# A change to a kernel

A Trainium2 kernel in raw Bass. Each change is traced through the code before it is run; then its result is given, and at the end why.

## The inputs

From the reference program:

~~~python
kernel_name = 'mk_cond_resid_d2_seqx_r4_969e3c'
~~~

The reference program's inputs, by name, type and shape:

~~~text
x: float32 [2, 1024, 256]
fside_Bx8_0: float32 [2, 8]
condB_sharedgateprob: float32 [2]
itok_B_0_2: int32 [2]
L0_cond_Wg: float32 [8, 256, 1024]
L0_cond_Wu: float32 [8, 256, 1024]
L0_cond_Wd: float32 [8, 1024, 256]
L0_cond_Sg: float32 [256, 1024]
L0_cond_Su: float32 [256, 1024]
L0_cond_Sd: float32 [1024, 256]
L1_cond_W1: float32 [256, 64]
L1_cond_b1: float32 [64]
L1_cond_v: float32 [64]
~~~

## The kernel

This version passes the check below. Parts that the changes do not touch are left out, as marked.

~~~python
import itertools
from contextlib import ExitStack
from math import prod
import concourse.bass as bass
from concourse import mybir
F32 = mybir.dt.float32
F32R = mybir.dt.float32r
I32 = mybir.dt.int32
ALU = mybir.AluOpType
ACT = mybir.ActivationFunctionType
AX_X = mybir.AxisListType.X
P = 128
# ... lines 13 to 16 left out
NP = 7
def cond_resid_kernel(nc, x, fside, shared_gate, prompt_type, Wg, Wu, Wd, Sg, Su, Sd, W1, b1, v, out):
    B, S, D = x.shape
    E, _, F = Wg.shape
    A = W1.shape[1]
    KD = D // P
    NT = S // BANK
# ... lines 24 to 26 left out
    PAIR = 2
    LAG = 2
    HB = LAG + 1
    WR = 3
    DR = 3
    DN = 8
    RAWS = 2
# ... lines 34 to 42 left out
    NU = len(uses)
# ... lines 44 to 50 left out
    round_at = {n - WR: n for n in range(WR, NU)}
    x_dram = x.rearrange("b (h j p) d -> b h p j d", p=P, j=PIECE)
    out_dram = out.rearrange("b (h j p) d -> b h p j d", p=P, j=PIECE)
    with ExitStack() as ctx:
# ... lines 55 to 86 left out
        w0_parts = place("w0_parts", [P, 2, NP - 2, P], F32R, l1_at[1])
# ... lines 88 to 95 left out
        raw = place("raw", [P, RAWS, 8, PAIR * P], F32, work_at)
# ... lines 97 to 134 left out
        zero = sb("zero", [P, 1])
        warm = sb("warm", [P, 1])
        ident = sb("ident", [P, P])
        before = sb("before", [P, P])
        after = sb("after", [P, P])
# ... lines 140 to 211 left out
        wq_kept = nc.dram_tensor("wq_kept", [NU, P, 2, NP, P], F32, kind="Internal").ap()
# ... lines 213 to 216 left out
        e_ps = bank("e_ps")
        v_both = banks("v_both", 2)
# ... lines 219 to 230 left out
        xT_done = sem("xT_done")
        xT_copied = sem("xT_copied")
        xT_own = sem("xT_own")
        s_done = [sem(f"s_done{b}") for b in range(B)]
        w0_stored = sem("w0_stored")
        xs_hi_done = [sem(f"xs_hi_done{b}") for b in range(B)]
        xs_split = [sem(f"xs_split{b}") for b in range(B)]
        staged_g = [sem(f"staged_g{s}") for s in range(RAWS)]
        staged_u = [sem(f"staged_u{s}") for s in range(RAWS)]
# ... lines 240 to 246 left out
        t_step = sem("t_step")
        gu0_hi_done = sem("gu0_hi_done")
        gu0_split = sem("gu0_split")
        gu1_hi_done = sem("gu1_hi_done")
        gu1_split = sem("gu1_split")
        gu_hi_done = sem("gu_hi_done")
        gu_split = sem("gu_split")
# ... lines 254 to 258 left out
        p_done = {q: sem(f"p{q}_done") for q in range(1, NP + 1)}
        seeded = sem("seeded")
# ... lines 261 to 359 left out
        def weights(i):
            return wq[:, i % WR, 0], wq[:, i % WR, 1]
# ... lines 362 to 365 left out
        UP0 = [w[:, 0:2, :] for w in weights(2)]
# ... lines 367 to 370 left out
        LAST = [[g_ps[:], v_ps[0]], [acc[0][1], e_ps[:]]]
        ATT = [[e_ps[:]], [acc[1][1][:, 0:BANK // 2], acc[1][0][:, 0:BANK // 2]]]
# ... lines 373 to 383 left out
            return c_hi[q][p % len(c_hi[q])][:], c_lo[q][p % len(c_lo[q])][:]
        CONST_STEPS = 6 + 6 + 12 + 4 + 6 + 6 + 2 + B * (6 + 6 + 3)
        SQ = {5: 0, 7: 1, 6: 2, 3: 3}
        X1_AT = 20
# ... lines 388 to 393 stand in the diff
            return s_tmp[SQ[q]][:]
        def x_source(b, q):
            if q in SQ:
                return sum_of(b, q)
# ... lines 398 to 402 left out
        def load_w(queue, m, w, tiles, rows, sem):
            e, f = uses[m * PAIR]
            n = len(tiles)
            s, at, cols = m % RAWS, tiles[0] * P, slice((f + tiles[0]) * P, (f + tiles[0] + n) * P)
            queue.dma_start(raw[:, s, rows, at:at + n * P],
                            w[e % E][:, cols].rearrange("(k p) f -> p k f", p=P)).then_inc(sem, 16)
        def load_gu(queue, m):
            g, u = (Wg, Wu) if uses[m * PAIR][0] < E else ([Sg], [Su])
            load_w(queue, m, g, range(PAIR), slice(1, 3), staged_g[m % RAWS])
            load_w(queue, m, u, range(PAIR), slice(0, 4, 3), staged_u[m % RAWS])
        MOVES = list(itertools.product(range(KD), range(P // CUT), range(P // CUT)))
        def move_x1(queue, b, n):
            k, a, c = MOVES[n]
            cols = slice(k * P + a * CUT, k * P + (a + 1) * CUT)
# ... lines 417 to 425 left out
        def load_x_cut(queue, k, a):
            rows = slice(a * CUT, (a + 1) * CUT)
# ... lines 428 to 430 left out
        def _(sp):
# ... lines 432 to 434 left out
            load_w(sp, 0, Wg, (1,), slice(1, 3), staged_g[0])
            load_w(sp, 0, Wu, (1,), slice(0, 4, 3), staged_u[0])
            for i in range(NJ // PIECE):
                sp.wait_ge(x_loaded[i], 16)
            load_gu(sp, 1)
            sp.dma_start(probs[:], fside.unsqueeze(0).broadcast_to([P, B, E])).then_inc(gates_loaded, 16)
            sp.dma_start(sg[:], shared_gate.unsqueeze(0).broadcast_to([P, B])).then_inc(gates_loaded, 16)
            load_d(sp, 0)
            load_d(sp, 1)
            sp.dma_start(ptype_i[:], prompt_type.unsqueeze(0).broadcast_to([P, B])).then_inc(l1_loaded, 16)
            sp.dma_start(W1_sb[:], W1.rearrange("(k p) a -> p k a", p=P)).then_inc(l1_loaded, 16)
            for t in range(NT):
                sp.dma_start(b1_sb[t * A:(t + 1) * A, :], b1.unsqueeze(1)).then_inc(l1_loaded, 16)
                sp.dma_start(v_sb[t * A:(t + 1) * A, t:t + 1], v.unsqueeze(1)).then_inc(l1_loaded, 16)
# ... lines 449 to 453 left out
            for n in range(NU):
                m = n // PAIR + RAWS
                if n == 0:
                    sp.wait_ge(gu0_split, 1)
# ... lines 458 to 470 stand in the diff
                        load_x_cut(sp, k, n - 4)
                if n % PAIR == 0 and n // PAIR >= KEEP:
                    keep_d(n // PAIR - KEEP)
            def fetch_d(p):
# ... lines 475 to 482 left out
            for n in range(NU):
# ... lines 484 to 489 left out
                if n == 0:
                    sp.wait_ge(w0_stored, 16)
                sp.dma_start(wq[:, i % WR].bitcast(F32), wq_kept[n]).then_inc(wq_fetched[i % WR], 16)
# ... lines 493 to 508 left out
        def _(pool):
# ... lines 510 to 515 left out
            def t_made(ins):
                t_steps[0] += 1
                ins.then_inc(t_step, 1)
                pool.wait_ge(t_step, t_steps[0])
            nc.gpsimd.memset(zero[:], 0.0).then_inc(ones_ready, 1)
# ... lines 521 to 524 left out
            def split(src, hi, lo, n, hi_done, hi_count, lo_done):
                nc.gpsimd.tensor_tensor(hi, src, zero[:, 0:1].unsqueeze(2).broadcast_to([P, n, P]),
                                        ALU.add).then_inc(hi_done, 1)
                pool.wait_ge(hi_done, hi_count)
                nc.gpsimd.tensor_tensor(lo, src, hi.bitcast(F32), ALU.subtract).then_inc(lo_done, 1)
            def combine(s, cols):
                w = raw[:, s, :, cols]
                n = cols.stop - cols.start
                t_made(nc.gpsimd.tensor_tensor(w[:, 4:6, :], w[:, 1:4:2, :],
                                               w[:, 0:1, :].broadcast_to([P, 2, n]), ALU.subtract))
                t_made(nc.gpsimd.tensor_tensor(w[:, 6, :], w[:, 3, :], w[:, 4, :], ALU.add))
                t_made(nc.gpsimd.tensor_tensor(w[:, 7, :], w[:, 2, :], w[:, 6, :], ALU.subtract))
            def split_d(n):
                if n == 0:
                    pool.wait_ge(staged_d[0], 16)
                own = slice(n * KD, (n + 1) * KD)
                hi, lo = wd[:, 0, 0, own, :], wd[:, 0, 1, own, :]
                nc.gpsimd.tensor_tensor(hi, raw_d[0][:, own, :], zero[:, 0:1].unsqueeze(2).broadcast_to([P, KD, P]),
                                        ALU.add).then_inc(d_hi_done, 1)
                pool.wait_ge(d_hi_done, n + 1)
                nc.gpsimd.tensor_tensor(lo, raw_d[0][:, own, :], hi.bitcast(F32), ALU.subtract).then_inc(d_split, 1)
            def rest_d(k):
                own = slice(0, PAIR * KD)
                pool.wait_ge(d_hi_done, PAIR + k)
                nc.gpsimd.tensor_tensor(wd[:, k % DR, 1, own, :], raw_d[k % RAWD][:, own, :],
                                        wd[:, k % DR, 0, own, :].bitcast(F32), ALU.subtract).then_inc(d_split, PAIR)
            td_steps = [0]
            def sums_d(k):
# ... lines 553 to 557 left out
                td_made(nc.gpsimd.tensor_tensor(w[:, 4:6, :], w[:, 1:4:2, :], w[:, 0:2, :], ALU.subtract))
                td_made(nc.gpsimd.tensor_tensor(w[:, 6, :], w[:, 3, :], w[:, 4, :], ALU.subtract))
                td_made(nc.gpsimd.tensor_tensor(w[:, 7, :], w[:, 2, :], w[:, 6, :], ALU.subtract))
            def rest_td(k):
                pool.wait_ge(td_hi_done, k + 1)
# ... lines 563 to 583 stand in the diff
                                                  pattern=[[sign, P]], channel_multiplier=-sign))
                const(nc.gpsimd.iota(lane_i[:], pattern=[[0, 1]], base=0, channel_multiplier=1))
                const(nc.gpsimd.iota(to_i[:], pattern=[[1, NJ]], base=0, channel_multiplier=0))
                const(nc.gpsimd.tensor_copy(lane[:], lane_i[:]))
                const(nc.gpsimd.tensor_copy(to[:], to_i[:]))
            def lanes():
                for at in LANES[1:]:
                    const(nc.gpsimd.tensor_scalar(lane[at:at + LANE, :], lane[at:at + LANE, :], -float(at), None, ALU.add))
# ... lines 592 to 594 left out
            def lane_parts():
                for k in range(3):
                    const(nc.gpsimd.tensor_tensor(lane[:], lane[:], lane_at[:, k:k + 1], ALU.subtract))
            def lane_signs():
                const(nc.gpsimd.tensor_scalar(first_lane[:], lane_at[:, 0:1], -1.0 / NJ, 1.0, ALU.mult, ALU.add))
                for low, sign, k in ((low_sum, sum_sign, 0), (low_carry, carry_sign, 1)):
                    const(nc.gpsimd.tensor_scalar(low[:], lane_at[:, k:k + 1], lane_at[:, k + 1:k + 2], 1.0 / NJ,
                                                  ALU.subtract, ALU.mult))
                    const(nc.gpsimd.tensor_scalar(sign[:], low[:], -2.0, 1.0, ALU.mult, ALU.add))
# ... lines 604 to 620 left out
            def biases():
                for flag, w in ((f_before, w_before), (f_after, w_after), (f_self, w_self)):
                    const(nc.gpsimd.tensor_scalar(flag[:], w[:], 1.0, -NEG_INF, ALU.subtract, ALU.mult))
                const(nc.gpsimd.tensor_tensor(cnt_slope[:], w_before[:], w_after[:], ALU.subtract))
                const(nc.gpsimd.tensor_scalar(cnt_rest[:], w_after[:], float(S - 1), None, ALU.mult))
                const(nc.gpsimd.tensor_tensor(cnt_rest[:], cnt_rest[:], w_self[:], ALU.add))
            def mask_of(b):
                one = slice(b, b + 1)
                const(nc.gpsimd.tensor_scalar(cnt[:, b, :], pos[:], cnt_slope[:, one], cnt_rest[:, one],
                                              ALU.mult, ALU.add))
                const(nc.gpsimd.tensor_scalar(mask[:, b, :], ident[:], w_self[:, one], None, ALU.mult))
                const(nc.gpsimd.tensor_scalar(mask_part[:], before[:], w_before[:, one], None, ALU.mult))
                const(nc.gpsimd.tensor_tensor(mask[:, b, :], mask[:, b, :], mask_part[:], ALU.add))
            def mask_after(b):
                const(nc.gpsimd.tensor_scalar(mask_part[:], after[:], w_after[:, b:b + 1], None, ALU.mult))
                const(nc.gpsimd.tensor_tensor(mask[:, b, :], mask[:, b, :], mask_part[:], ALU.add))
            def block_masks(b):
                one = slice(b, b + 1)
                for m, one_way, other_way in ((blk_mask, blk_before, blk_after), (blk_mask_to, blk_after, blk_before)):
                    const(nc.gpsimd.tensor_scalar(m[:, b, :], one_way[:], w_before[:, one], None, ALU.mult))
                    const(nc.gpsimd.tensor_scalar(blk_part[:], other_way[:], w_after[:, one], None, ALU.mult))
                    const(nc.gpsimd.tensor_tensor(m[:, b, :], m[:, b, :], blk_part[:], ALU.add))
            def mask_ends(b):
                for m in (mask[:, b, :], blk_mask[:, b, :], blk_mask_to[:, b, :]):
                    const(nc.gpsimd.tensor_scalar(m, m, 1.0, -NEG_INF, ALU.subtract, ALU.mult))
            def wide_mask():
                const(nc.gpsimd.tensor_copy(ident_r[:], ident[:]))
                const(nc.gpsimd.tensor_tensor(mask_wide[:], mask[:, 1, :].unsqueeze(1).broadcast_to([P, BANK // P, P]),
                                              zero[:, 0:1].unsqueeze(2).broadcast_to([P, BANK // P, P]), ALU.add))
            def make_gates():
                pool.wait_ge(gates_loaded, 2 * 16)
                nc.gpsimd.tensor_scalar(sg_rest[:], sg[:], -1.0, 1.0, ALU.mult, ALU.add).then_inc(gate_step, 1)
                nc.gpsimd.tensor_copy(gates[:, :, E:NEXP], sg[:].unsqueeze(2)).then_inc(gate_step, 1)
# ... lines 654 to 668 stand in the diff
                if n % PAIR == 0:
                    if k >= 1:
                        rest_d(k)
                    if k >= 1:
                        rest_td(k - 1)
# ... lines 674 to 680 left out
            def rest_carry(b, n):
                half = slice(n * BANK, (n + 1) * BANK)
                pool.wait_ge(carry_exp, b * NJ + (n + 1) * BANK // P)
                nc.gpsimd.tensor_tensor(carry_low[b][:], carry[b][:, half], low_carry[:, 0:1].broadcast_to([P, BANK]),
# ... lines 685 to 687 left out
                nc.gpsimd.tensor_tensor(carry_r[b][:, half], carry_low[b][:], carry_r[b][:, half].bitcast(F32),
                                        ALU.add).then_inc(carry_done, 1)
            def sums_h(p):
# ... lines 691 to 696 left out
                nc.gpsimd.tensor_tensor(s3[:], a_own[:], a21[p % 2][:], ALU.subtract).then_inc(sum_made["s3"], 1)
                pool.wait_ge(sum_made["s3"], p + 1)
                pool.wait_ge(h_done[1], i + 2)
                nc.gpsimd.tensor_tensor(a21[p % 2][:], a21[p % 2][:], a_own[:], ALU.add).then_inc(sum_made["s1"], 1)
                pool.wait_ge(c_split["s3"], p + 1)
                nc.gpsimd.tensor_tensor(s3[:], a_own[:], s3[:], ALU.subtract).then_inc(sum_made["s2"], 1)
# ... lines 703 to 705 left out
                nc.gpsimd.tensor_tensor(a12[:], a12[:], s3[:], ALU.subtract).then_inc(sum_made["s4"], 1)
            def join():
                joins = [0]
                def joined_to(d, t, src):
                    dst = xT[:, 1, d, t * BANK:(t + 1) * BANK]
                    joins[0] += 1
                    nc.gpsimd.tensor_tensor(dst, dst, src, ALU.add).then_inc(joined, 1)
# ... lines 713 to 720 left out
            def split_x1(n, part):
                two = slice(n * JB, (n + 1) * JB)
                if part == 0:
                    nc.gpsimd.tensor_tensor(x1_hi[:, two, :], x1[0][:, two, :],
                                            zero[:, 0:1].unsqueeze(2).broadcast_to([P, JB, XA]),
                                            ALU.add).then_inc(x1_rounded, 1)
                else:
                    pool.wait_ge(x1_rounded, n + 1 - NB // 2)
                    nc.gpsimd.tensor_tensor(x1_lo[:, two, :], x1[0][:, two, :], x1_hi[:, two, :].bitcast(F32),
                                            ALU.subtract).then_inc(x1_split, 1)
# ... lines 731 to 781 left out
            nc.gpsimd.tensor_tensor(pick[:], blk_pick[rows, :].unsqueeze(2).broadcast_to([2 * LANE, NJ, P]),
                                    zero[rows, 0:1].unsqueeze(2).broadcast_to([2 * LANE, NJ, P]),
                                    ALU.add).then_inc(pick_made, 1)
# ... lines 785 to 787 left out
            nc.gpsimd.tensor_tensor(prob_lo[:, half, :], probT[0][:, half, :], prob_hi[:, half, :].bitcast(F32),
                                    ALU.subtract).then_inc(prob_split, 1)
# ... lines 790 to 795 left out
            two = slice(blocks.start, blocks.stop)
            nc.gpsimd.tensor_tensor(x2[:, b, two, :], x2[:, b, two, :], x1[b][:, two, 0:D], ALU.add).then_inc(x1_added, 1)
        @block.scalar
        def _(act):
            load_x(act, 1)
            load_w(act, 0, Wg, (0,), slice(1, 3), first_g)
            load_w(act, 0, Wu, (0,), slice(0, 4, 3), first_u)
            act.wait_ge(ones_ready, 2)
            nc.scalar.activation(warm[:], zero[:], ACT.Silu).then_inc(warm_done, 1)
            def copy_xT(b, *blocks):
                for t, k in blocks:
                    act.wait_ge(xT_done, (b * NT + t) * KD + k + 1)
                    nc.scalar.activation(xT[:, b, k, t * BANK:(t + 1) * BANK], acc[k][t][:],
                                         ACT.Copy).then_inc(xT_copied, 1)
            def round_x(b, q):
                if (b, q) == (1, ROUNDED[1][0]):
                    act.wait_ge(w0_stored, 16)
                if q in SQ:
                    act.wait_ge(s_done[b], SQ[q] + 1)
                elif b == 0:
                    act.wait_ge(xT_done, BLOCK[q][0] * KD + BLOCK[q][1] + 1)
                else:
# ... lines 818 to 824 stand in the diff
                    act.wait_ge(p_done[3], n - WR + 1)
                    act.wait_ge(wq_stored[n % WR], n // WR * 16)
                s, j = n // PAIR % RAWS, n % PAIR
                part = slice(2 if n == 1 else 0, NP)
                nc.scalar.activation(weights(n)[0][:, part, :], raw[:, s, 1 + part.start:8, j * P:(j + 1) * P],
                                     ACT.Copy).then_inc(gu_hi_done, 1)
            def round_d(k):
# ... lines 832 to 835 left out
                own = slice(0, PAIR * KD)
# ... lines 837 to 840 left out
                                     ACT.Copy).then_inc(td_hi_done, 1)
            def seed(i):
                act.wait_ge(p_done[1], i + 1)
                if i >= NU + 2:
                    act.wait_ge(h_done[0], i - 1)
                elif i >= 2:
                    act.wait_ge(h_split[0], i - 1)
                elif i == 1:
                    act.wait_ge(xs_split[0], ROUNDED[0].index(5) + 1)
                nc.scalar.activation(v_ps[i % 2][:], g_ps[:], ACT.Copy).then_inc(seeded, 1)
            def gate_first(i):
                act.wait_ge(p_done[2], i + 1)
                if i >= 2:
                    act.wait_ge(h_done[0], i - 1)
                nc.scalar.activation(silu0[:, i % 2, :], g_ps[:], ACT.Silu).then_inc(silu0_done, 1)
            def keep_p7(i):
                act.wait_ge(p_done[7], i + 1)
                if i > 1:
                    act.wait_ge(up1_done, i - 1)
                nc.scalar.activation(p7_sb[:], e_ps[:], ACT.Copy).then_inc(p7_copied, 1)
            def keep_v(i):
                act.wait_ge(p_done[6], i + 1)
                if i > 1:
                    act.wait_ge(gate1_done, i - 1)
                nc.scalar.activation(v_part[:], v_ps[i % 2][:], ACT.Copy).then_inc(v_copied, 1)
            def gate_second(i):
                if i == 0:
                    act.wait_ge(p_done[4], 1)
                else:
                    act.wait_ge(gate1_done, i)
                    act.wait_ge(h_done[1], i)
                nc.scalar.activation(silu1[:], gate1[:] if i else e_ps[:], ACT.Silu).then_inc(silu1_done, 1)
            def round_h(t, i):
                act.wait_ge(h_done[t], i + 1)
                if i >= HB:
                    act.wait_ge(down_done[t], i - HB + 1)
                nc.scalar.activation(h_hi[t][:, i % HB, :], h_of(t, i), ACT.Copy).then_inc(h_hi_done[t], 1)
            def round_c(q, p):
                hi = home(q, p)[0]
# ... lines 880 to 904 left out
                nc.scalar.activation(hi, src[:], ACT.Copy).then_inc(c_hi_done[q], 1)
# ... lines 906 to 912 left out
            def copy_col(b):
                act.wait_ge(col_done, b + 1)
                nc.scalar.activation(score_col[:, b, :].rearrange("p (n j) -> p n j", j=NJ),
                                     COL.unsqueeze(1).broadcast_to([P, P // NJ, NJ]), ACT.Copy).then_inc(col_ready, 1)
# ... lines 917 to 977 left out
            round_x(0, 1)
            round_x(0, 2)
            act.wait_ge(xT_done, KD + 1)
            nc.scalar.activation(X21[0], acc[0][1][:], ACT.Copy).then_inc(xs_hi_done[0], 1)
            act.wait_ge(xs_split[0], 1)
            copy_xT(0, BLOCK[1])
            round_x(0, 4)
            act.wait_ge(staged_g[0], 16)
            nc.scalar.activation(weights(1)[0][:, 0:2, :], raw[:, 0, 1:3, P:PAIR * P], ACT.Copy).then_inc(gu1_hi_done, 1)
            act.wait_ge(xs_split[0], 2)
            copy_xT(0, BLOCK[2])
            gate_first(0)
            round_x(0, 5)
            act.wait_ge(xs_split[0], ROUNDED[0].index(4) + 1)
# ... lines 992 to 1030 stand in the diff
                    round_c("s1", p - 1)
                    round_c("s2", p - 1)
                seed(i + 1)
                gate_second(i)
                first_bank(L1_STEP.get(i))
                if p:
                    round_c("s4", p - 1)
                gate_first(i + 1)
                if p == SPS:
                    round_c("s3", p)
                keep_p7(i + 1)
                round_c("a11", p)
                keep_v(i + 1)
                second_bank(L1_STEP.get(i))
            def odd(i, p):
                if p < SPS:
                    round_c("s3", p)
                if i + 1 < NG:
                    seed(i + 1)
# ... lines 1050 to 1052 left out
                gate_second(i)
                if i + 1 < NG:
                    gate_first(i + 1)
                round_c("a22", p)
                if i + 1 < NG:
                    keep_p7(i + 1)
                round_c("a12", p)
                if i + 1 < NG:
                    keep_v(i + 1)
# ... lines 1062 to 1095 left out
        def _(dve):
# ... lines 1097 to 1099 left out
            def combine_x(b, q):
                a11, a12, a21, a22 = (half_of(b, t, k) for t in range(NT) for k in range(KD))
                if b:
                    dve.wait_ge(xs_split[0], len(ROUNDED[0]))
                    dve.wait_ge(x_turned, KD * NT)
                dst = sum_of(b, q)
                if q == 5:
                    ins = nc.vector.scalar_tensor_tensor(out=dst, in0=a22 if b else acc[1][1][:], scalar=-1.0, in1=a21,
                                                         op0=ALU.mult, op1=ALU.subtract)
                elif q == 7:
                    ins = nc.vector.tensor_tensor(dst, a11, a21 if b else acc[0][1][:], ALU.subtract)
                elif q == 6:
                    dve.wait_ge(s_done[b], SQ[5] + 1)
                    ins = nc.vector.scalar_tensor_tensor(out=dst, in0=sum_of(b, 5), scalar=-1.0, in1=a11,
                                                         op0=ALU.mult, op1=ALU.subtract)
                else:
                    dve.wait_ge(s_done[b], SQ[6] + 1)
                    ins = nc.vector.tensor_tensor(dst, a12, sum_of(b, 6), ALU.subtract)
                ins.then_inc(s_done[b], 1)
            def turn_x(k, t):
                half = slice(t * BANK, (t + 1) * BANK)
                dve.wait_ge(x_cut_loaded[k], P // CUT * 16)
                nc.vector.transpose(xT[:, 1, k, half], x_cut[:, k, half]).then_inc(x_turned, 1)
            def rest_x(b, q):
                dve.wait_ge(xs_hi_done[b], ROUNDED[b].index(q) + 1)
                nc.vector.tensor_tensor(xs_lo[b][:, XQ[q], :], x_source(b, q),
# ... lines 1126 to 1131 stand in the diff
                nc.vector.tensor_tensor(lo[:, part, :], raw[:, s, 1 + part.start:8, j * P:(j + 1) * P],
                                        hi[:, part, :].bitcast(F32), ALU.subtract).then_inc(gu_split, 1)
            rest_x(0, 1)
            rest_x(0, 2)
            dve.wait_ge(xs_hi_done[0], ROUNDED[0].index(0) + 1)
            nc.vector.tensor_copy(half_of(0, 1, 0), acc[0][1][:]).then_inc(xT_own, 1)
            nc.vector.tensor_tensor(X21[1], acc[0][1][:], X21[0].bitcast(F32), ALU.subtract).then_inc(xs_split[0], 1)
            dve.wait_ge(xs_hi_done[0], ROUNDED[0].index(4) + 1)
            dve.wait_ge(xT_own, 1)
            combine_x(0, 5)
            rest_x(0, 4)
            dve.wait_ge(gu1_hi_done, 1)
            nc.vector.tensor_tensor(weights(1)[1][:, 0:2, :], raw[:, 0, 1:3, P:PAIR * P],
                                    weights(1)[0][:, 0:2, :].bitcast(F32), ALU.subtract).then_inc(gu1_split, 1)
            dve.wait_ge(xT_copied, COPIED.index(1) + 1)
            dve.wait_ge(xs_split[0], ROUNDED[0].index(0) + 1)
            combine_x(0, 7)
            rest_x(0, 5)
# ... lines 1150 to 1158 stand in the diff
            REST_X1 = {X1_AT + 9 + 2 * k: (q,) for k, q in enumerate(ROUNDED[1])}
            def gate_of(i):
                b, n = groups[i][:2]
                e = uses[n][0]
                return gates[:, b, e:e + 1]
            def second_gate(i):
                dve.wait_ge(p_done[4], i + 1)
                dve.wait_ge(v_copied, i)
                if i:
                    dve.wait_ge(silu1_done, i)
                nc.vector.tensor_tensor(gate1[:], e_ps[:], v_part[:], ALU.add).then_inc(gate1_done, 1)
            def second_up(i):
                dve.wait_ge(p_done[5], i + 1)
                dve.wait_ge(p7_copied, i)
                if 1 <= i <= PAIR:
                    dve.wait_ge(h_done[1], i)
                nc.vector.tensor_tensor(up1[:], v_ps[i % 2][:], p7_sb[:], ALU.add).then_inc(up1_done, 1)
            def hidden_second(i):
                dve.wait_ge(silu1_done, i + 1)
                if i:
                    dve.wait_ge(up1_done, i)
                else:
                    dve.wait_ge(p_done[3], 1)
                if i >= NU:
                    r, p = i - NU, (i - NU) // PAIR
                    if i == NU:
                        dve.wait_ge(gu_split, NU - 1)
                        dve.wait_ge(gu0_split, 3)
                        dve.wait_ge(d_split, NU)
                        dve.wait_ge(td_split, NU // PAIR)
                    if r % PAIR == 0:
                        dst = a21[p % 2]
                        if p >= 2:
                            dve.wait_ge(c_split["s1"], p - 1)
                    else:
                        dst = a_own
                        dve.wait_ge(c_split["a11"], p + 1)
                        if p < SPS:
                            dve.wait_ge(sum_made["s3"], p + 1)
                else:
                    dst = h1
                    if i:
                        dve.wait_ge(h_split[1], i)
                    else:
                        dve.wait_ge(gate_step, 3)
                nc.vector.scalar_tensor_tensor(out=dst[:], in0=silu1[:], scalar=gate_of(i), in1=up1[:] if i else UP0_BANK[:],
                                               op0=ALU.mult, op1=ALU.mult).then_inc(h_done[1], 1)
            def hidden_first(i):
                if i == 0:
                    dve.wait_ge(gate_step, 3)
                dve.wait_ge(silu0_done, i + 1)
                dve.wait_ge(p_done[3] if i else p_done[6], i + 1)
                if i < NU:
                    dst = v_ps[i % 2][:]
                else:
                    r, p = i - NU, (i - NU) // PAIR
                    if r % PAIR == 0:
                        dst = a_own[:]
                        if p:
                            dve.wait_ge(c_split["a22"], p)
                            dve.wait_ge(sum_made["s2"], p)
                    else:
                        dst = a12[:]
                        if p:
                            dve.wait_ge(c_split["s4"], p)
                nc.vector.scalar_tensor_tensor(out=dst, in0=silu0[:, i % 2, :], scalar=gate_of(i),
                                               in1=v_ps[i % 2][:], op0=ALU.mult, op1=ALU.mult).then_inc(h_done[0], 1)
            def rest_c(q, p):
                src = {"a11": a_own, "a22": a_own, "a12": a12, "s1": a21[p % 2], "s2": s3,
                       "s3": a21[p % 2] if p == SPS else s3, "s4": a12}[q]
                hi, lo = home(q, p)
                dve.wait_ge(c_hi_done[q], p + 1)
                nc.vector.tensor_tensor(lo, src[:], hi.bitcast(F32), ALU.subtract).then_inc(c_split[q], 1)
            def empty(i):
# ... lines 1233 to 1239 left out
                nc.vector.tensor_tensor(dst, TURN, dst, ALU.add).then_inc(emptied, 1)
            def rest_h(t, i):
                dve.wait_ge(h_hi_done[t], i + 1)
                nc.vector.tensor_tensor(h_lo[t][:, i % HB, :], h_of(t, i), h_hi[t][:, i % HB, :].bitcast(F32),
                                        ALU.subtract).then_inc(h_split[t], 1)
            def add_acc(t):
                half = slice(t * BANK, (t + 1) * BANK)
                dve.wait_ge(down_done[t], NU)
                for d in range(KD):
                    nc.vector.tensor_tensor(xT[:, 0, d, half], acc[d][t][:], xT[:, 0, d, half],
                                            ALU.add).then_inc(acc_read[t], 1)
            def last_adds():
                dve.wait_ge(res_step, 4)
                dve.wait_ge(emptied, LAST_TURN - FIRST_TURN + 1)
                for t, d, at, n in ((0, 0, 0, BANK), (0, 1, 0, BANK), (1, 0, 0, BANK),
# ... lines 1255 to 1259 left out
                    nc.vector.tensor_tensor(some, LAST[t][d][:, at:at + n], some, ALU.add).then_inc(acc_read[t], 1)
# ... lines 1261 to 1276 left out
                step_done("before", b, nc.vector.tensor_tensor_scan(
                    row_before[b][:, 1:P], row[b][:, 0:P - 1], row[b][:, 0:P - 1], NEG_INF, ALU.max, ALU.max))
                step_done("after", b, nc.vector.tensor_tensor_scan(
                    row_after[b][:, P - 2::-1], row[b][:, P - 1:0:-1], row[b][:, P - 1:0:-1], NEG_INF,
                    ALU.max, ALU.max))
# ... lines 1282 to 1344 left out
            def rest_sum(b):
                dve.wait_ge(sum_rounded, b + 1)
                nc.vector.scalar_tensor_tensor(out=blk_sum[:, b, :], in0=SUM[b], scalar=low_sum[:, 0:1],
                                               in1=blk_sum[:, b, :].bitcast(F32), op0=ALU.mult,
                                               op1=ALU.add).then_inc(sum_copied, 1)
            def finish(b, *parts):
                for k in parts:
                    blocks = PARTS[b][k]
                    j, n = blocks.start, b * NJ + blocks.start
                    some, at = slice(j, blocks.stop), slice(j % HEAD, j % HEAD + len(blocks))
# ... lines 1355 to 1360 left out
                    if (b, k) == SCALED:
                        continue
                    after_step(f"rden{j}", b)
                    for i in blocks:
                        nc.vector.scalar_tensor_tensor(out=x2[:, b, i, :], in0=pair[:, i % HEAD, 0:D],
                                                       scalar=rden[:, b, i:i + 1], in1=x1[b][:, i, 0:D],
                                                       op0=ALU.mult, op1=ALU.add).then_inc(out_done, 1)
# ... lines 1368 to 1379 left out
                elif k in (5, 6):
                    spread_out(0, k - 5)
            def second_layer_bank(k):
                if k == 3:
                    carried_maxima(0)
# ... lines 1385 to 1406 stand in the diff
                hidden_first(i)
                rest_h(1, i)
                rest_h(0, i)
                if i in TURN_X1:
                    turn_x(*TURN_X1[i])
                for q in COMBINE_X1.get(i, ()):
                    combine_x(1, q)
                for q in REST_X1.get(i, ()):
                    rest_x(1, q)
            def even(i, p):
                second_gate(i)
# ... lines 1418 to 1420 left out
                second_up(i)
                hidden_second(i)
                second_layer_bank(L1_STEP.get(i))
                if p == 0:
                    c12, c22 = into("s4", 1), into("s1", 1)
                    nc.vector.tensor_tensor(c12, c12, c22, ALU.subtract).then_inc(x_less, 1)
# ... lines 1427 to 1429 left out
                hidden_first(i)
# ... lines 1431 to 1449 left out
            def last_odd(i, p):
# ... lines 1451 to 1456 left out
                nc.vector.tensor_tensor(res[:], P_BANK["s2"], res[:], ALU.add).then_inc(res_step, 1)
# ... lines 1458 to 1460 left out
                nc.vector.tensor_tensor(p7_sb[:], P_BANK["s3"], res[:], ALU.add).then_inc(res_step, 1)
# ... lines 1462 to 1465 left out
                nc.vector.tensor_tensor(c11, P_BANK["a11"], c11, ALU.add).then_inc(res_step, 1)
                block_weights(0)
                dve.wait_ge(res_step, 2)
                nc.vector.tensor_tensor(c21, c21, p7_sb[:], ALU.add).then_inc(res_step, 1)
# ... lines 1470 to 1493 left out
        def _(pe):
            def transpose_x(t):
                n = NJ // NT
                for k in range(KD):
# ... lines 1498 to 1502 left out
                    mm.then_inc(xT_done, 1)
            def keep_busy(n, *banks):
                for k in range(n):
                    nc.tensor.matmul(banks[k % len(banks)][:], blank[:, 0:P], blank[:], start=True, stop=True)
# ... lines 1507 to 1510 left out
            def product(q, i, ps, start):
                b = groups[i][0]
                if i == first_of_b[b]:
                    pe.wait_ge(xs_split[b], XQ[q] + 1)
                elif i == 1:
                    pe.wait_ge(xs_split[0], ROUNDED[0].index(q) + 1)
                hi, lo = weights(i)
                three_pass(ps[:], hi[:, WQ[q], :], lo[:, WQ[q], :], xs_hi[b][:, XQ[q], :], xs_lo[b][:, XQ[q], :],
                           start, True).then_inc(p_done[q], 1)
            def first_group(first_half):
# ... lines 1521 to 1528 left out
                for ps, w, t, signals in steps:
                    for k in range(KD):
                        if ps is g_ps:
                            pe.wait_ge(gu0_split, 1)
                            pe.wait_ge(xs_split[0], k + 1)
                        elif ps is v_ps[0]:
                            pe.wait_ge(gu0_split, 2)
                        elif ps is e_ps and k == 0:
                            pe.wait_ge(xs_split[0], ROUNDED[0].index(0) + 1)
                        elif ps is e_ps:
                            pe.wait_ge(xs_split[0], ROUNDED[0].index(4) + 1)
                        else:
                            pe.wait_ge(xT_copied, COPIED.index(4) + 1)
# ... lines 1542 to 1545 left out
            def gate_start(i):
                if i == 1:
                    pe.wait_ge(gu1_split, 1)
                elif i < NU:
                    pe.wait_ge(gu_split, i)
# ... lines 1551 to 1559 left out
            def p7(i):
                if i == 1:
                    pe.wait_ge(gu_split, i)
# ... lines 1563 to 1576 left out
            def p3(i):
                pe.wait_ge(up1_done, i)
                product(3, i, v_ps[i % 2], False)
            def down(t, i):
                b, n, first, end = groups[i]
                pe.wait_ge(d_split, n + 1)
                if first and b == 0:
                    pe.wait_ge(xs_split[0], len(ROUNDED[0]))
                    pe.wait_ge(xT_own, 1)
                    pe.wait_ge(xT_copied, len(BLOCK))
# ... lines 1587 to 1703 left out
            def bank_free(n):
# ... lines 1705 to 1710 left out
                elif n >= len(POOLED):
                    if n - len(POOLED) in BY_ACT:
                        pe.wait_ge(scaled, BY_ACT.index(n - len(POOLED)) + 1)
# ... lines 1714 to 1766 left out
                    pe.wait_ge(silu0_done, L1_AT + L1_EVERY * k + 2)
                    score_rows(0)
            pe.wait_ge(blank_ready, 1)
            keep_busy(7, *v_ps)
            pe.wait_ge(ident_ready, 1)
# ... lines 1772 to 1778 stand in the diff
            gate_end(1)
            p7(1)
            p6(1)
            for i in range(1, NG):
                if i == L1_AT:
# ... lines 1784 to 1792 left out
                        own_sum("a11", p)
                        own_sum("s3", p)
                    else:
                        own_sum("s2", p)
                elif i >= LAG:
# ... lines 1798 to 1807 stand in the diff
                if i >= NU + LAG:
                    turn_sum(i)
                elif i >= LAG:
                    down(1, i - LAG)
            last_down(0, 1)
# ... lines 1813 to 1856 left out
~~~

## The check

Each version is built for the chip and then run in the instruction-level simulator with its race detector on. The run must end, and the outputs must be finite and agree with the reference within bounds. A version can fail by a data race, a semaphore race, a deadlock, NaN or inf, wrong values, a read of memory that it has not written, or a refusal by the build. The simulator fills memory that was never written with NaN and refuses most reads of bytes that still belong to an earlier tile.

## Change 1, to the kernel above

~~~diff
--- before.py
+++ after.py
@@ -388,6 +388,10 @@
         BLOCK = {1: (0, 0), 2: (0, 1), 4: (1, 1)}
         ROUNDED = ((1, 2, 0, 4, 5, 7, 6, 3), (1, 2, 7, 6, 4, 5, 3))
         COPIED = (1, 2, 4)
+        def sums_made(n):
+            singles = range(PAIR, 3 * PAIR)
+            before = n // PAIR if n not in singles else 1 + n - PAIR
+            return 3 * (before + 1 + (len(singles) // PAIR if n >= singles.stop else 0))
         def sum_of(b, q):
             if b == 0:
                 return {7: acc[0][1], 5: v_ps[1], 6: acc[0][0], 3: acc[1][0]}[q][:]
@@ -458,13 +462,13 @@
                     sp.dma_start(wq_kept[0][:, :, 0:2, :], wq[:, 0, :, 0:2, :].bitcast(F32)).then_inc(wq_stored[0], 16)
                     continue
                 sp.wait_ge(gu_split, n)
-                if n == 1:
-                    sp.wait_ge(gu0_split, 3)
-                    sp.dma_start(wq_kept[0][:, :, 2:NP, :], w0_parts[:].bitcast(F32)).then_inc(w0_stored, 16)
-                if n % PAIR == PAIR - 1 and m < NU // PAIR:
+                if n % PAIR == PAIR - 1 and PAIR < m < NU // PAIR:
                     load_gu(sp, m)
                 sp.dma_start(wq_kept[n], wq[:, n % WR].bitcast(F32)).then_inc(wq_stored[n % WR], 16)
-                if n == 1:
+                if n == 2:
+                    sp.wait_ge(gu0_split, 3)
+                    load_gu(sp, PAIR)
+                    sp.dma_start(wq_kept[0][:, :, 2:NP, :], w0_parts[:].bitcast(F32)).then_inc(w0_stored, 16)
                     load_d(sp, 2)
                 if 4 <= n < 4 + P // CUT:
                     for k in range(KD):
@@ -563,21 +567,37 @@
                 nc.gpsimd.tensor_tensor(wd[:, k % DR, 1, 4:DN, :], raw_d[k % RAWD][:, 4:DN, :],
                                         wd[:, k % DR, 0, 4:DN, :].bitcast(F32), ALU.subtract).then_inc(td_split, 1)
             def combine_pair(m):
-                s = m % RAWS
-                if m:
-                    pool.wait_ge(staged_g[s], (m // RAWS + 1) * 16)
-                    pool.wait_ge(staged_u[s], (m // RAWS + 1) * 16)
-                    combine(s, slice(0, PAIR * P))
-                    return
+                pool.wait_ge(staged_g[m % RAWS], (m // RAWS + 1) * 16)
+                pool.wait_ge(staged_u[m % RAWS], (m // RAWS + 1) * 16)
+                combine(m % RAWS, slice(0, PAIR * P))
+            def combine_one(n):
+                m, j = n // PAIR, n % PAIR
+                pool.wait_ge(staged_g[m % RAWS], (m // RAWS + 1) * 16)
+                pool.wait_ge(staged_u[m % RAWS], (m // RAWS + 1) * 16)
+                combine(m % RAWS, slice(j * P, (j + 1) * P))
+            def split_first():
                 hi, lo = weights(0)
-                w = raw[:, s, :, 0:P]
+                w = raw[:, 0, :, 0:P]
                 pool.wait_ge(first_g, 16)
                 split(w[:, 1:3, :], hi[:, 0:2, :], lo[:, 0:2, :], 2, gu0_hi_done, 1, gu0_split)
                 pool.wait_ge(first_u, 16)
                 split(w[:, 0:4:3, :], UP0[0], UP0[1], 2, gu0_hi_done, 2, gu0_split)
-                pool.wait_ge(staged_g[s], 16)
-                pool.wait_ge(staged_u[s], 16)
-                combine(s, slice(0, PAIR * P))
+            def parts_hi():
+                pool.wait_ge(xT_done, KD * NT)
+                nc.gpsimd.tensor_tensor(w0_parts[:, 0], raw[:, 0, 3:8, 0:P],
+                                        zero[:, 0:1].unsqueeze(2).broadcast_to([P, NP - 2, P]),
+                                        ALU.add).then_inc(gu0_hi_done, 1)
+            def parts_lo():
+                pool.wait_ge(gu0_hi_done, 3)
+                nc.gpsimd.tensor_tensor(w0_parts[:, 1], raw[:, 0, 3:8, 0:P], w0_parts[:, 0].bitcast(F32),
+                                        ALU.subtract).then_inc(gu0_split, 1)
+            def rest_w(n):
+                hi, lo = weights(n)
+                s, j = n // PAIR % RAWS, n % PAIR
+                pool.wait_ge(gu_hi_done, n)
+                pool.wait_ge(gu_split, n - 1)
+                nc.gpsimd.tensor_tensor(lo[:], raw[:, s, 1:8, j * P:(j + 1) * P], hi[:].bitcast(F32),
+                                        ALU.subtract).then_inc(gu_split, 1)
             def edges():
                 for m, sign in ((before, 1), (after, -1)):
                     const(nc.gpsimd.affine_select(out=m[:], in_=ones[:], compare_op=ALU.is_gt, fill=0.0, base=0,
@@ -654,15 +674,20 @@
                 pool.wait_ge(gate_step, 2)
                 nc.gpsimd.tensor_tensor(gates[:, :, 0:E], probs[:], sg_rest[:].unsqueeze(2).broadcast_to([P, B, E]),
                                         ALU.mult).then_inc(gate_step, 1)
+            split_first()
             combine_pair(0)
+            combine_one(2)
+            make_gates()
+            parts_hi()
+            combine_one(3)
+            parts_lo()
+            rest_w(3)
             for n in range(NU):
-                if n % PAIR == 0 and n + PAIR < NU:
+                if n == PAIR:
+                    combine_one(4)
+                    combine_one(5)
+                elif n % PAIR == 0 and n and n + PAIR < NU:
                     combine_pair(n // PAIR + 1)
-                if n == 0:
-                    make_gates()
-                if n == 0:
-                    pool.wait_ge(xT_done, KD * NT)
-                    split(raw[:, 0, 3:8, 0:P], w0_parts[:, 0], w0_parts[:, 1], NP - 2, gu0_hi_done, 3, gu0_split)
                 if n < PAIR:
                     split_d(n)
                 k = n // PAIR - 1
@@ -818,7 +843,7 @@
                     act.wait_ge(x_turned, BLOCK[q][1] * NT + BLOCK[q][0] + 1)
                 nc.scalar.activation(xs_hi[b][:, XQ[q], :], x_source(b, q), ACT.Copy).then_inc(xs_hi_done[b], 1)
             def round_w(n):
-                act.wait_ge(t_step, 3 * (n // PAIR + 1))
+                act.wait_ge(t_step, sums_made(n))
                 if n == 2:
                     act.wait_ge(p_done[3], 1)
                 if n >= WR:
@@ -992,39 +1017,46 @@
             copy_xT(0, BLOCK[4])
             round_x(0, 7)
             round_w(1)
+            seed(1)
             round_x(0, 6)
+            gate_second(0)
+            round_w(2)
+            keep_p7(1)
+            gate_first(1)
+            round_h(0, 0)
+            keep_v(1)
+            round_x(0, 3)
+            seed(2)
+            round_w(3)
+            gate_second(1)
+            keep_p7(2)
+            gate_first(2)
+            round_h(1, 0)
+            keep_v(2)
+            round_h(0, 1)
+            seed(3)
+            round_h(1, 1)
             ROUND_X1 = {X1_AT + 8 + 2 * k: (q,) for k, q in enumerate(ROUNDED[1])}
-            for i in range(NU):
-                seed(i + 1)
-                if i == 0:
-                    round_w(2)
-                elif i == 1:
-                    round_w(3)
+            for i in range(PAIR, NU):
+                if i > PAIR:
+                    seed(i + 1)
                 gate_second(i)
-                if i == 0:
-                    round_x(0, 3)
-                elif i == PAIR:
+                if i == PAIR:
                     round_w(4)
                 gate_first(i + 1)
-                if i < PAIR:
-                    keep_p7(i + 1)
-                    round_h(0, i)
-                    keep_v(i + 1)
-                    round_h(1, i)
-                else:
-                    round_h(1, i)
-                    keep_p7(i + 1)
-                    round_h(0, i)
-                    keep_v(i + 1)
-                if i in round_at and i > 1:
+                round_h(1, i)
+                keep_p7(i + 1)
+                round_h(0, i)
+                keep_v(i + 1)
+                if i in round_at:
                     round_w(round_at[i])
                 for q in ROUND_X1.get(i, ()):
                     round_x(1, q)
                 if i == PAIR:
                     round_td(0)
-                if i % PAIR and i > 1:
+                if i % PAIR:
                     round_td(i // PAIR)
-                elif i and i % PAIR == 0:
+                else:
                     round_d(i // PAIR)
             def even(i, p):
                 if p:
@@ -1126,6 +1158,8 @@
                                         xs_hi[b][:, XQ[q], :].bitcast(F32), ALU.subtract).then_inc(xs_split[b], 1)
             def rest_w(n):
                 dve.wait_ge(gu_hi_done, n)
+                if n == PAIR + 2:
+                    dve.wait_ge(gu_split, n - 1)
                 hi, lo = weights(n)
                 s, j = n // PAIR % RAWS, n % PAIR
                 part = slice(2 if n == 1 else 0, NP)
@@ -1150,9 +1184,6 @@
             combine_x(0, 6)
             rest_x(0, 7)
             rest_w(1)
-            dve.wait_ge(xs_hi_done[0], ROUNDED[0].index(6) + 1)
-            dve.wait_ge(xT_copied, COPIED.index(2) + 1)
-            combine_x(0, 3)
             rest_x(0, 6)
             COMBINE_X1 = {X1_AT + 2 * k: (q,) for k, q in enumerate(SQ)}
             TURN_X1 = {X1_AT - 8 + 2 * k * NT + 2 * t: (k, t) for k in range(KD) for t in range(NT)}
@@ -1385,22 +1416,27 @@
                     block_args(0)
                 elif k in (6, 7):
                     prob_args(0, k - 6)
-            for i in range(NU):
-                if i == 0:
-                    rest_w(2)
-                    rest_x(0, 3)
+            hidden_first(0)
+            rest_w(2)
+            dve.wait_ge(xT_copied, COPIED.index(2) + 1)
+            combine_x(0, 3)
+            rest_h(0, 0)
+            second_gate(1)
+            hidden_second(0)
+            second_up(1)
+            rest_x(0, 3)
+            hidden_first(1)
+            rest_h(1, 0)
+            rest_h(0, 1)
+            hidden_second(1)
+            second_up(2)
+            second_gate(2)
+            for i in range(PAIR, NU):
+                if i == PAIR:
+                    rest_h(1, 1)
                 else:
                     second_gate(i)
                     second_up(i)
-                if 1 <= i <= PAIR:
-                    rest_h(1, i - 1)
-                    if i == 1:
-                        rest_w(3)
-                if i < PAIR:
-                    hidden_first(i)
-                    hidden_second(i)
-                    rest_h(0, i)
-                    continue
                 hidden_second(i)
                 if i - 1 in round_at:
                     rest_w(round_at[i - 1])
@@ -1772,7 +1808,6 @@
             transpose_x(0)
             keep_busy(2, *v_ps)
             transpose_x(1)
-            keep_busy(2, e_ps)
             first_group(True)
             gate_start(1)
             first_group(False)
@@ -1798,10 +1833,13 @@
                     down(0, i - LAG)
                 if i + 1 < NG:
                     gate_end(i + 1)
-                p3(i)
+                if i > 1:
+                    p3(i)
                 if i + 1 < NG:
                     p7(i + 1)
                     p6(i + 1)
+                if i == 1:
+                    p3(i)
                 second_bank(L1_STEP.get(i))
                 if i == NG - 1:
                     last_down(0, 0)
~~~

### Trace

1. Hunks in order.
- Hunk 1 adds `sums_made(n)`, the `t_step` target per weight tile.
- Hunk 2 (SP) moves `load_gu(sp, 2)`, the `w0_parts` store and `load_d(sp, 2)` to `n == 2`. It touches raw slot 0, `w0_stored` and `staged_*[0]`.
- Hunks 3 and 4 (GpSimd) add `combine_one`, `split_first`, `parts_hi`, `parts_lo` and a GpSimd `rest_w`, with a new issue order. They touch `t_step`, `gu0_hi_done`, `gu0_split`, `gu_split` and raw slots 0 and 1.
- Hunk 5 changes the wait in `round_w`.
- Hunk 6 (ScalarE) unrolls the first groups. `seed(1)` now stands before `round_x(0, 6)`.
- Hunks 7 to 9 (VectorE) add a `gu_split` wait in `rest_w(4)`, move `combine_x(0, 3)` later and unroll groups 0 to 2.
- Hunks 10 and 11 (PE) drop `keep_busy(2, e_ps)` and put `p3(1)` after `p6(2)`.

2. Does `sums_made` match the sums made? `singles` is range(2, 6). n=0,1 give 3; n=2 gives 3*(1+1)=6; n=3 gives 9; n=4 gives 12; n=5 gives 15; n=6 gives 3*(3+1+2)=18; n=8 gives 21. GpSimd makes pair 0 (3), tiles 2 (6), 3 (9), 4 (12), 5 (15), then at loop n=4 `combine_pair(3)` (18), and so on. They agree.

3. Is raw slot 0 refilled too early? SP at n=2 waits `gu_split` 2 and `gu0_split` 3. The first covers `rest_w(1)` and, through it, ScalarE's `round_w(1)`. The second covers `parts_lo`, which follows `parts_hi`. `staged_g[0]` then goes from 16 to 32, which is what `combine_one(4)` asks: (2//2+1)*16=32. Slot 1 is refilled at n=3 (m=3), after `gu_split` 3. With PAIR=2, n=1 gives m=2 and `PAIR < m` excludes a second load. Closed.

4. Can `gu_split` be met by different increments? VectorE makes 1 and 2. GpSimd's `rest_w(3)` has `pool.wait_ge(gu_split, n - 1)`, so it adds the third only after 2. VectorE's `rest_w(4)` waits for 3 through `if n == PAIR + 2`. One chain, no ambiguity. `gu0_split` is 1, 2, 3, all from GpSimd. The operands of the new GpSimd subtraction are SBUF raw and wq, so no PSUM is touched.

5. Does GpSimd stall the start? `rest_w(3)` needs `gu_hi_done` 3, hence `round_w(3)`, which needs `t_step` 9, `p_done[3]` 1 and `wq_stored[0]` 16. The last comes from the n=0 store. GpSimd has made all nine steps and the gates before it waits. `split_d(0)` comes later, and only `down(…, 0)` needs it. Nothing visible in `round_w(3)`'s prerequisites needs `d_split`. No cycle.

6. `combine_x(0, 3)` lost its wait on `xs_hi_done[0]` for product 6. Is acc[0][0] or acc[1][0] exposed? `rest_x(0, 6)` now stands before it and itself waits `xs_hi_done[0]` for index 6 plus one. The `xT_copied` wait of 2 is kept, so ScalarE's copy of acc[1][0] is over before the overwrite. `s_done` 3 is waited inside. Closed.

7. ScalarE's new head is: `round_x(0, 7)`, `round_w(1)`, `seed(1)`, `round_x(0, 6)`. What does `seed(1)` write? `nc.scalar.activation(v_ps[i % 2][:], g_ps[:], ACT.Copy)` with i=1 writes v_ps[1]. What lives there? `sum_of(0, 5)` is v_ps[1]. Its readers are `round_x(0, 5)`, `rest_x(0, 5)`, and also `combine_x(0, 6)`, whose line is `in0=sum_of(b, 5), scalar=-1.0, in1=a11`.

8. VectorE order is `combine_x(0, 7)`, `rest_x(0, 5)`, `combine_x(0, 6)`, `rest_x(0, 7)`, `rest_w(1)`. `seed(1)` waits for `xs_split[0]` at `ROUNDED[0].index(5) + 1`. ROUNDED[0] is (1,2,0,4,5,7,6,3), so the value is 5. The fifth increment is made by `rest_x(0, 5)`, one instruction before `combine_x(0, 6)`. The wait therefore does not cover that later read of v_ps[1].

9. Does another wait before `seed(1)` cover it? `combine_x(0, 6)` signals `s_done[0]` 3, and the next VectorE signal after it is `xs_split[0]` 6. ScalarE's earlier waits are `s_done[0]` 2 for `round_x(0, 7)` (SQ[7]+1), `t_step` 3 for `round_w(1)`, and `xs_split[0]` up to 4 on the preceding lines. None reaches 3 or 6. Before the change, `round_x(0, 6)` came first and waited `s_done[0]` 3 (SQ[6]+1), which supplied this order. The move took that away.

10. Could PE supply it through `p_done[1]` 2? `gate_start(1)` waits `gu1_split` 1, raised on VectorE before `combine_x(0, 7)`. `product(1, 1, …)` waits `xs_split[0]` 1. The waits printed in `first_group` are `gu0_split` 1 and 2, `xs_split[0]` up to 4, and `xT_copied` 3. None follows `combine_x(0, 6)`. The rest of `gate_start` is left out, so a further wait there cannot be excluded, but no printed line gives one.

11. Consequence: ScalarE's write and VectorE's read of v_ps[1] have no order. The Trainium skill's PSUM page says two engines on one bank and quadrant at once raise a collision, and colliding reads return wrong data. If the write finishes first, `combine_x(0, 6)` would read group 1's seed in place of sum 5, making sums 6 and 3 wrong. The race detector should meet the unordered pair first.

12. Remaining VectorE order: `rest_h(0, 0)` gives `h_split[0]` 1, and `seed(2)` waits for it. `second_up(1)` follows `hidden_second(0)`, meeting `h_done[1]` 1. `rest_h(1, 0)` precedes `hidden_second(1)`, which rewrites h1 only after `h_split[1]` 1. `second_gate(1)` waits `silu1_done` 1, given by `gate_second(0)`, which now stands before `round_w(2)`. These close.

13. PE: `p3(1)` after `p7(2)` and `p6(2)`. `p3(1)` adds to v_ps[1] and waits `up1_done` 1; `p6(2)` uses v_ps[0], seeded by `seed(2)`. `keep_p7(2)` needs `up1_done` 1, which `second_up(1)` gives without `p3(1)`. ScalarE's `seed(2)` needs `h_split[0]` 1, from `round_h(0, 0)` earlier on its queue. `p3(1)` also waits `xs_split[0]` 8, given by `rest_x(0, 3)` before `hidden_first(1)`. No cycle in the printed lines. Dropping `keep_busy` removes only warming matmuls.

14. Weighing. The counts, the raw slot reuse and the unrolled chains hold. One fault stands: `seed(1)` overwrites v_ps[1] with only `xs_split[0]` 5 behind it, while `combine_x(0, 6)` still reads that bank. It is met in the first groups, ahead of any output comparison. The doubt is an unseen wait in `gate_start`. The forecast is a data race on the PSUM bank v_ps[1].

Verdict before the run: it fails with a data race (chance of passing: 14 in 100).

### Result

The version failed with a data race.

~~~text
PsumBankConflict: PSUM bank conflict (core 0): Activation WRITE(v_both) and the earlier DVE READ(v_both) both use PSUM bank 7, partitions 0-31, and nothing orders them: the earlier instruction is DVE instruction #11 and engine Activation is only synchronized with DVE instructions through #10.
Prior Instruction I-6320 : DVE TensorScalarPtr wait:S[s_done0]>=1 out=[dt.float32@acc_of0_set:[[1024, 128], [1, 512]]] in=[dt.float32@v_both_set+512:[[1024, 128], [1, 512]], -1, dt.float32@xT_50_set:[[4096, 128], [1, 512]]] op0=AluOpType.mult reverse0=False op1=AluOpType.subtract reverse1=False apply_transpose=False is_tensor_scalar_addr=False is_scalar_tensor_tensor=True is_tensor_tensor_scan=False negate_second_output=False  update:S[s_done0]++1
Current Instruction I-2349 : ACT Activation wait:S[xs_split0]>=5 out=[dt.float32@v_both_set+512:[[1024, 128], [1, 512]]] in=[dt.float32@g_ps_set:[[512, 128], [1, 512]], 0, 1, 0] func=ActivationFunctionType.Copy  update:S[seeded]++1
~~~

## Trying a fix

Steps 8 and 9 found this fault: ACT I-2349 is `seed(1)`, whose `xs_split0` wait of 5 reaches DVE #10, `rest_x(0, 5)`, while I-6320, DVE #11, is `combine_x(0, 6)` reading bank 7. `seed(1)` needs `s_done[0]` 3; waiting there keeps the new order.

~~~diff
--- before.py
+++ after.py
@@ -873,4 +873,5 @@
                 elif i == 1:
                     act.wait_ge(xs_split[0], ROUNDED[0].index(5) + 1)
+                    act.wait_ge(s_done[0], SQ[6] + 1)
                 nc.scalar.activation(v_ps[i % 2][:], g_ps[:], ACT.Copy).then_inc(seeded, 1)
             def gate_first(i):
~~~

`combine_x(0, 6)` raises `s_done[0]` to 3, so its read of `v_ps[1]` precedes the seed. It needs nothing that ScalarE issues after `seed(1)`, so no cycle appears. The fourth increment, from `combine_x(0, 3)`, itself follows the third, so the count is safe. The main risk is a second fault in the reordered first groups, hidden until now, since parts of `gate_start`, `gate_end` and `p6` are left out; the printed chains close. Chance of passing: 80 in 100.

The patched version passed the check.

The run confirms that the added `s_done[0]` wait of 3 orders the seed behind the read, and that the check shows no second fault; the patched version was not run on a chip. The patch cures the fault and undoes no line of the change. It gives up the chance for `seed(1)` to overlap `combine_x(0, 6)`, which the shared bank forbids anyway.

## Why change 1 failed

In the kernel before the change, `round_x(0, 6)` came ahead of `seed(1)` and its wait on `s_done[0]` supplied the order. The deciding rule is the Trainium skill's PSUM page: ScalarE and VectorE on one bank and quadrant at once raise a collision, and colliding reads mostly get wrong data. A chip would be exposed whenever the two meet. If the write came first, sum 6 would be built from the seed, and sum 3 with it (not run).

The trace in hindsight. Steps 7 to 9 decided it, and the values they recount, 5, 3 and 2, hold.

Step 5 is false where it says of `split_d(0)` that "only `down(…, 0)` needs it". `hidden_second` at `NU` also has `dve.wait_ge(d_split, NU)`. The absence of a cycle there is unaffected.

Step 10 left `gate_start` open; the message settles it, since Activation is synchronized only through DVE #10. Step 13's "`p6(2)` uses v_ps[0]" holds: the body of `p6` is left out, but the printed `keep_v` waits for `p_done[6]` and then copies `v_ps[i % 2]`. Step 13 is wrong to take `h_split[0]` 1 from `round_h(0, 0)`, which raises `h_hi_done[0]`; VectorE's `rest_h(0, 0)` raises `h_split[0]`, as step 12 says. The absence of a cycle there is unaffected. The run of the patched version showed no second fault.

To carry over. When an engine's instructions are reordered, check whether the one moved later held the wait that protected a bank which the one moved earlier overwrites. Compare the counts of the remaining waits with each other engine's last earlier use of the bank, whether a read or a write, and not with a use before that.
